# A change to a kernel

A Trainium2 kernel in raw Bass for eight cores. Each change is traced through the code before it is run; then its result is given, and at the end why.

## The inputs

From the reference program:

~~~python
kernel_name = 'mk_seq_postln_d1_jaxref_r8_8a362b'
~~~

The reference program's inputs, by name, type and shape, before any split over the cores:

~~~text
L0_attn_x: float32 [16, 512, 128]
L0_attn_Wq: float32 [128, 128]
L0_attn_bq: float32 [128]
L0_attn_Wk: float32 [128, 128]
L0_attn_bk: float32 [128]
L0_attn_Wv: float32 [128, 128]
L0_attn_bv: float32 [128]
L0_attn_Wo: float32 [128, 128]
L0_attn_bo: float32 [128]
L0_attn_Wks: float32 [128]
L0_attn_bks: float32 []
L0_ffn_gate_w: float32 [8, 128]
L0_ffn_w1: float32 [8, 128, 128]
L0_ffn_w2: float32 [8, 128, 128]
L0_ffn_w3: float32 [8, 128, 128]
L0_ffn_w1s: float32 [1, 128, 128]
L0_ffn_w2s: float32 [1, 128, 128]
L0_ffn_w3s: float32 [1, 128, 128]
~~~

## The kernel

This version passes the check below. Parts that the changes do not touch are left out, as marked.

~~~python
from contextlib import ExitStack
import numpy as np
import concourse.bass as bass
from concourse import mybir
ALU = mybir.AluOpType
ACT = mybir.ActivationFunctionType
F32 = mybir.dt.float32
BF16 = mybir.dt.bfloat16
F32R = mybir.dt.float32r
AX_X = mybir.AxisListType.X
CORES = 8
P = 128
BATCH, T, C = 16, 512, 128
SEQS = BATCH // CORES
HEADS = 16
HS = C // HEADS
KEEP = 64
QB = 64
NBLK = T // QB
NCAND = NBLK - 1
TURNS = SEQS * NBLK
EXPERTS = 8
# ... lines 23 to 28 left out
SCALE = 1.0 / HS ** 0.5
EPS = 1e-5
MASKED = -1e30
KVS = 2 * C + 1
HALVES = 2
SLOTS = HEADS // HALVES
PAIRS = SLOTS // 2
GRP = 4
VW = C + 2 * HS
VRING = 3
KRING = 3
# ... lines 40 to 46 stand in the diff
    r = np.arange(P)[:, None]
    c = np.arange(P)[None, :]
    u = r % QB
    t = {
        "ident": (r == c),
        "before": (r < c),
# ... lines 53 to 58 stand in the diff
        "odd": (r // HS % 2 == np.arange(2)[None, :]),
        "head": (r // HS % SLOTS == np.arange(SLOTS)[None, :]),
    }
    return np.concatenate([np.asarray(t[n], np.float32).reshape(P, w) for n, w in CONST_PARTS], axis=1)
def post_ln_layer(nc, x, x_t, wq_t, bq, w_kvs, b_kvs, wo_t, bo, gate_t, w1, w3, w2, consts, out):
    gate_dram = nc.dram_tensor("gate_dram", (UNITS, EXPERTS, UTOK), F32, kind="Internal").ap()
    with ExitStack() as ctx:
        def sb(name, shape, dt=F32):
            return ctx.enter_context(nc.sbuf_tensor(name, shape, dt))
        def bank(name):
            return ctx.enter_context(nc.psum_tensor(name, [P, 512], F32))
        def sem(name):
            return ctx.enter_context(nc.semaphore(name))
        table = sb("table", [P, sum(w for _, w in CONST_PARTS)])
        at, tables = 0, {}
        for n, w in CONST_PARTS:
            tables[n] = table[:, at:at + w]
            at += w
        ident = tables["ident"]
        ident_bf = sb("ident_bf", [P, P], BF16)
# ... lines 79 to 84 stand in the diff
        wkvs_sb = sb("wkvs_sb", [P, KVS])
        bias_all = sb("bias_all", [P, KVS])
        bias_new = sb("bias_new", [P, KVS])
        wo2 = sb("wo2", [P, 2, C])
        bo_sb = sb("bo_sb", [P, C])
        gate_w = sb("gate_w", [P, EXPERTS])
        w_hi = sb("w_hi", [P, 2, NE, HIDDEN], F32R)
        w_lo = sb("w_lo", [P, 2, NE, HIDDEN], F32R)
# ... lines 93 to 110 stand in the diff
        perm = sb("perm", [P, KEEP])
# ... lines 112 to 118 stand in the diff
        z1 = sb("z1", [P, UNITS, UT, C])
        stats = sb("stats", [P, 2, UT, 6])
        mv = sb("mv", [P, 2, UT, 2])
# ... lines 122 to 126 left out
        x1 = sb("x1", [P, UNITS, UT, C])
# ... lines 128 to 139 left out
        gate_b = [sb("gate_b", [P, EXPERTS, UTOK]),
                  qbd_bf[:].rearrange("p s k j q -> p (s k j q)").bitcast(F32).rearrange("p (e t) -> p e t", e=EXPERTS)]
        n_in = 2 * NE * HIDDEN
        arrivals = gate_b[0][:].rearrange("p e t -> p (e t)")
# ... lines 144 to 150 stand in the diff
        y_sb = xn_sb[:].rearrange("p s t c -> p (s t) c").rearrange("p (u j) c -> p u j c", j=UT)
        bank_a = [bank("bank_a0"), bank("bank_a1")]
        bank_b = [bank("bank_b0"), bank("bank_b1")]
# ... lines 154 to 160 stand in the diff
        gate_out = sem("gate_out")
        gate_in = [sem("gate_in0"), sem("gate_in1")]
        y_out = sem("y_out")
        q_done, kv_done, tp_done, count_done = sem("q_done"), sem("kv_done"), sem("tp_done"), sem("count_done")
        a_done, b_done, o_done, y_done = sem("a_done"), sem("b_done"), sem("o_done"), sem("y_done")
        x1t_done, logit_done, gatet_done = sem("x1t_done"), sem("logit_done"), sem("gatet_done")
# ... lines 167 to 173 stand in the diff
        tables_ready, ones_zeroed = sem("tables_ready"), sem("ones_zeroed")
        qbf_ready, qhi_ready, q_lo_done = sem("qbf_ready"), sem("qhi_ready"), sem("q_lo_done")
        kvs_ready, ties_done, beats_ready = sem("kvs_ready"), sem("ties_done"), sem("beats_ready")
        perm_ready, mask_ready, max_ready = sem("perm_ready"), sem("mask_ready"), sem("max_ready")
        rden_done, attn_ready, z1_ready = sem("rden_done"), sem("attn_ready"), sem("z1_ready")
        stats_done, mv_ready, x1_ready = sem("stats_done"), sem("mv_ready"), sem("x1_ready")
# ... lines 180 to 199 stand in the diff
                eng.wait_ge(s, count)
        def turn_of(i):
            return i % SEQS, i // SEQS
        def cand_of(k):
# ... lines 204 to 211 stand in the diff
            half = TILES // UNITS
            return t // half, half * s + t % half
        def mask_of(s, k):
            return mask0[:] if k == 0 else mask[:, s, k - 1, :]
        def banks_of(n):
            return bank_a if n % 2 == 0 else bank_b
# ... lines 218 to 220 left out
        @block.sync
        def _(sp):
            sp.dma_start(xt_sb[:, 0, :], x_t[0]).then_inc(xt_in[0], 16)
# ... lines 224 to 233 stand in the diff
                sp.wait_ge(gate_out, 16 * u + 16)
                if u == 0:
                    sp.wait_ge(w_lo_ready, len(W_PIECES))
                    sp.wait_ge(wo2_ready, 1)
                else:
                    sp.wait_ge(a_done, HALVES * TURNS)
                for part, e in enumerate((slice(0, GATES_FIRST), slice(GATES_FIRST, EXPERTS))):
                    sp.dma_start(gate_b[u][:, e, :].rearrange("p e t -> p (e t)"),
# ... lines 242 to 244 left out
            for u in range(UNITS):
                sp.wait_ge(y_ready, u + 1)
                for s in range(SEQS):
                    sp.dma_start(out[s].rearrange("(t p) c -> p t c", p=P)[:, half * u:half * (u + 1), :],
                                 y_sb[:, u, half * s:half * (s + 1), :]).then_inc(y_out, 16)
            sp.wait_ge(y_out, 16 * UNITS * SEQS)
        @block.gpsimd
# ... lines 252 to 273 stand in the diff
                pool.tensor_copy(
                    vals[:, s, c % VRING].rearrange("p (r w) -> p r w", w=VW)[:, :, 0:C].rearrange(
                        "p r (g m) -> p r g m", g=GRP)[:, :, :, 0:2 * HS],
                    kvs[:, s, c % 2, C:2 * C].rearrange("p (g r i) -> p r g i", g=GRP, r=2)).then_inc(vals_ready, 1)
            def weigh(i):
                pool.wait_ge(exp_done, HALVES * i + 2)
                e = probs[0:QB, i % 2]
                pool.tensor_tensor(e, e, tables["times"][0:QB, :].unsqueeze(1).to_broadcast([QB, HEADS, QB]),
                                   ALU.mult).then_inc(weighted, 1)
            def inverse_deviation(u, sets, moments_ready, added, ready):
                pool.wait_ge(moments_ready, u + 1)
                pool.tensor_tensor(var[:, sets], mv[:, sets, :, 1], eps[:], ALU.add).then_inc(added, 1)
                pool.wait_ge(added, u + 1)
                pool.tensor_tensor(rstd[:, sets], var[:, sets], minus_half[:], ALU.pow).then_inc(ready, 1)
            def scale_x(n):
# ... lines 289 to 293 left out
                wait(pool, x_lo_ready[n % 2], n // 2)
                pool.tensor_tensor(x_of(n), x1t[:, u, :], gate_b[u][:, ORDER[e], :], ALU.mult).then_inc(xe_ready, 1)
            def lower_x(n):
# ... lines 297 to 322 stand in the diff
                if 0 <= i - W_LO_AT < len(W_PIECES):
                    w, of = W_PIECES[i - W_LO_AT]
                    pool.wait_ge(w_hi_ready, i - W_LO_AT + 1)
                    pool.tensor_tensor(w_lo[:, w, of, :], w_in[:, w, of, :], w_hi[:, w, of, :], ALU.subtract).then_inc(w_lo_ready, 1)
# ... lines 327 to 338 left out
        def _(pe):
            def mm(out_, lhs, rhs, start=True, stop=True):
                return pe.matmul(out_, lhs, rhs, start=start, stop=stop, skip_group_check=True)
            m_read = [q_lo_done, 0]
            def use_bank_m(reader, count_after):
                wait(pe, *m_read)
                m_read[:] = reader, count_after
            def queries(s):
                pe.wait_ge(xt_in[s], 16)
                use_bank_m(q_lo_done, s + 1)
                mm(bank_m[:], wq_sb[:], xt_sb[:, s, :]).then_inc(q_done, 1)
            def project(s, c):
                if c == 1:
                    pe.wait_ge(xt_in[s], 16)
                    mm(bank_kv[s][:, 0:KVS], xt_sb[:, s, 0:P], wkvs_sb[:]).then_inc(kv_done, 1)
                    return
                pe.wait_ge(mask_ready, nth(s, c - 1))
                mm(bank_kv[s][KEEP:P, 0:KVS], xt_sb[:, s, QB * c:QB * (c + 1)], wkvs_sb[:])
                pe.wait_ge(perm_ready, nth(s, c - 1))
                mm(bank_kv[s][0:KEEP, 0:KVS], perm[:], kvs[:, s, (c - 1) % 2, :]).then_inc(kv_done, 1)
# ... lines 359 to 365 stand in the diff
                mm(bank_kv[s][:, 3 * P:4 * P], seen_bf[:], beats[:], stop=False)
                mm(bank_kv[s][:, 3 * P:4 * P], ident_bf[:], future_bf[:], start=False).then_inc(count_done, 1)
# ... lines 368 to 402 stand in the diff
                s, k = turn_of(i)
                c = cand_of(k)
                wait(pe, attn_ready, i)
                pe.wait_ge(vals_ready, nth(s, c))
                pe.wait_ge(exp_done, HALVES * i + 2)
                if k == 0:
                    pe.wait_ge(weighted, s + 1)
                for col in range(2):
                    for r in range(2):
                        for g in range(GRP):
                            rows = slice(32 * g, 32 * g + 32)
                            lhs = ones_pair[:, r, :] if col else vals[:, s, c % VRING, C * r + 32 * g:C * r + 32 * g + 32]
                            h = 4 * g + 2 * r
                            last = mm(bank_o[rows, P * col:P * (col + 1)], lhs,
                                      probs[:, i % 2, h:h + 2, :].rearrange("p h q -> p (h q)"),
                                      start=col == 0 and r == 0, stop=r == 1)
                last.then_inc(o_done, 1)
            def project_out(s, t):
                n = nth_tile(s, t)
                pe.wait_ge(attn_ready, SEQS * (2 * t + 1) + s + 1)
# ... lines 423 to 425 left out
                for h in range(2):
                    last = mm(bank_m[:, 0:C], attn[:, s, h].rearrange("p k q -> p (k q)"), wo2[:, h, :],
                              start=h == 0, stop=h == 1)
                last.then_inc(y_done, 1)
            def turn_x1(u):
                pe.wait_ge(x1_ready, u + 1)
                use_bank_m(x1t_ready, u + 1)
                for t in range(UT):
                    last = pe.transpose(bank_m[:, t * P:(t + 1) * P], x1[:, u, t, :], ident)
                last.then_inc(x1t_done, 1)
            def gate_logits(u):
                use_bank_m(lsub_ready, u + 1)
                for t in range(UT):
                    last = mm(bank_m[:, EXPERTS * t:EXPERTS * (t + 1)], x1t[:, u, t * P:(t + 1) * P], gate_w[:])
                last.then_inc(logit_done, 1)
            def turn_gates(u):
                pe.wait_ge(gate_ready, u + 1)
                use_bank_m(gate_rows_ready, u + 1)
                for t in range(UT):
                    last = pe.transpose(bank_m[0:EXPERTS, t * P:(t + 1) * P], gate[:, t, :], ident)
                last.then_inc(gatet_done, 1)
            def up(n):
                e = ORDER[n % NE]
                if n == 0:
                    pe.wait_ge(max_ready, HALVES * TURNS)
                    pe.wait_ge(w_lo_ready, len(W_PIECES))
                elif n == 1:
                    pe.wait_ge(exp_done, HALVES * TURNS)
# ... lines 454 to 456 left out
                hi, lo = x_hi[:, n % 2, :], x_lo[:, n % 2, :]
                for w, (bank_, done) in enumerate(zip(banks_of(n), (g_done, u_done))):
                    mm(bank_[:], w_hi[:, w, e, :], hi, stop=False)
                    mm(bank_[:], w_hi[:, w, e, :], lo, start=False, stop=False)
                    mm(bank_[:], w_lo[:, w, e, :], hi, start=False).then_inc(done, 1)
            def down(n):
                u, e = n // NE, n % NE
# ... lines 464 to 470 stand in the diff
                if e == NE - 1:
                    last.then_inc(ffn_done, 1)
            pe.wait_ge(wq_in, 16 * N_WQ)
            queries(0)
            pe.wait_ge(wkvs_in, 16)
            for s in range(SEQS):
                project(s, 1)
            pe.wait_ge(table_in, 16)
            turn(0, 1)
            pe.wait_ge(tables_ready, 1)
            for i in range(TURNS + 2):
                s, k = turn_of(i)
                s1, k1 = turn_of(i - 1)
                if 1 <= i and k1 + 2 <= NCAND:
                    turn(s1, k1 + 2)
                if i < TURNS:
                    logits_a(i)
                if i == 0:
                    queries(1)
                if i == 14:
                    turn_gates(0)
                if i < TURNS and k < NCAND:
                    count(s, k + 1)
                if 1 <= i <= TURNS:
# ... lines 495 to 504 stand in the diff
                    turn_x1(0)
                if i == 13:
                    gate_logits(0)
# ... lines 508 to 521 left out
                    turn_gates(1)
        @block.scalar
        def _(act):
# ... lines 525 to 559 stand in the diff
                               bank_b[g][:], ACT.Exp, scale=SCALE).then_inc(exp_done, 1)
            def copy_x1t(u):
                act.wait_ge(x1t_done, u + 1)
                act.wait_ge(kv_done, nth(SEQS - 1, NCAND))
                act.activation(x1t[:, u], bank_m[:], ACT.Copy).then_inc(x1t_ready, 1)
# ... lines 565 to 567 left out
            def copy_gates(u):
                act.wait_ge(gatet_done, u + 1)
                wait(act, gate_out, 16 * u)
# ... lines 571 to 577 stand in the diff
                else:
                    act.wait_ge(x1t_ready, n // NE + 1)
                act.activation(x_hi[:, n % 2, :], x_of(n), ACT.Copy).then_inc(x_hi_ready, 1)
            def tanh(n):
                act.wait_ge(g_done, n + 1)
                if n < 2:
# ... lines 584 to 605 stand in the diff
                    w, of = W_PIECES[i - W_HI_AT]
                    act.wait_ge(weights_in, 16 * N_WEIGHTS)
                    act.activation(w_hi[:, w, of, :], w_in[:, w, of, :], ACT.Copy).then_inc(w_hi_ready, 1)
# ... lines 609 to 623 left out
                    copy_gates(1)
        @block.vector
# ... lines 626 to 631 stand in the diff
            dve.wait_ge(table_in, 16)
            dve.tensor_copy(ident_bf[:], ident)
# ... lines 634 to 655 stand in the diff
                own = kvs[:, s, c % 2, 2 * C:KVS]
# ... lines 657 to 686 stand in the diff
                dve.reciprocal(rden[:].rearrange("p h q -> p (h q)"), bank_o[:, P:2 * P]).then_inc(rden_done, 1)
                dve.wait_ge(rden_done, i + 1)
                if k >= 2 and k % 2 == 0:
                    dve.wait_ge(y_done, nth_tile(s, k // 2 - 1))
                dve.tensor_tensor(attn[:, s, :, k % 2, :], bank_o[:, 0:P].rearrange("p (h q) -> p h q", h=2), rden[:],
                                  ALU.mult).then_inc(attn_ready, 1)
            def residual(s, t):
# ... lines 694 to 698 left out
                dve.tensor_tensor(z1[:, u, j, :], bank_m[:, 0:C], xn_sb[:, s, t, :], ALU.add).then_inc(z1_ready, 1)
            def moments(u, sets, z, summed, ready):
# ... lines 701 to 703 left out
                for t in range(UT):
                    last = dve.bn_aggr(mv[:, sets, t, :], stats[:, sets, t, :])
                last.then_inc(ready, 1)
# ... lines 707 to 709 left out
            def norm1(u):
                dve.wait_ge(rstd_ready, u + 1)
                for t in range(UT):
                    last = dve.tensor_scalar(x1[:, u, t, :], z1[:, u, t, :], mv[:, 0, t, 0:1], rstd[:, 0, t:t + 1],
                                             ALU.subtract, ALU.mult)
                last.then_inc(x1_ready, 1)
            def norm2_moments(u):
                dve.wait_ge(ffn_done, u + 1)
                dve.tensor_tensor(z2[:, u], bank_kv[u][:].rearrange("p (t c) -> p t c", c=C), x1[:, u], ALU.add).then_inc(z2_ready, 1)
                dve.wait_ge(z2_ready, u + 1)
                moments(u, 1, z2[:, u], stats2_done, mv2_ready)
            def norm2(u):
                dve.wait_ge(rstd2_ready, u + 1)
                for t in range(UT):
                    last = dve.tensor_scalar(y_sb[:, u, t, :], z2[:, u, t, :], mv[:, 1, t, 0:1], rstd[:, 1, t:t + 1],
                                             ALU.subtract, ALU.mult)
                last.then_inc(y_ready, 1)
# ... lines 727 to 729 left out
            def gates_shift(u):
                logits = bank_m[:, 0:UT * EXPERTS].rearrange("p (t e) -> p t e", e=EXPERTS)
                dve.wait_ge(logit_done, u + 1)
                dve.tensor_reduce(lmax[:], logits, AX_X, ALU.max).then_inc(gate_step, 1)
                dve.wait_ge(gate_step, GATE_STEPS * u + 1)
                dve.tensor_tensor(lsub[:], logits, lmax[:].unsqueeze(2).to_broadcast(over_e),
                                  ALU.subtract).then_inc(lsub_ready, 1)
# ... lines 737 to 741 left out
            def gates_softmax(u):
# ... lines 743 to 745 left out
                gate_chain(u, dve.tensor_tensor(score[:], lexp[:], linv[:].unsqueeze(2).to_broadcast(over_e), ALU.mult), 4)
                other, own = pairs_of_scores()
                gate_chain(u, dve.tensor_tensor(equal[:], other, own, ALU.is_equal), 5)
                ee = equal[:].rearrange("p t e f -> p t (e f)")
                gate_chain(u, dve.tensor_tensor(ee, ee, tables["lower8"].unsqueeze(1).to_broadcast(
                    [P, UT, EXPERTS ** 2]), ALU.mult), 6)
            def gates_choose(u):
                other, own = pairs_of_scores()
                gate_chain(u, dve.tensor_tensor(better[:], other, own, ALU.is_gt), 7)
                gate_chain(u, dve.tensor_tensor(better[:], better[:], equal[:], ALU.add), 8)
                gate_chain(u, dve.tensor_reduce(rank8[:], better[:], AX_X, ALU.add), 9)
# ... lines 757 to 764 stand in the diff
                gated = tanh_g[:, n % 2]
                bank_of_g, bank_of_u = banks_of(n)
                dve.scalar_tensor_tensor(gated, gated, 1.0, bank_of_g[:], ALU.add, ALU.mult).then_inc(gated_done, 1)
                dve.wait_ge(u_done, n + 1)
                dve.wait_ge(gated_done, n + 1)
                dve.scalar_tensor_tensor(hid[:, n % 2, :], gated, 0.5, bank_of_u[:], ALU.mult, ALU.mult).then_inc(hid_ready, 1)
# ... lines 771 to 808 stand in the diff
                    last.then_inc(wo2_ready, 1)
                if i == 11:
# ... lines 811 to 819 left out
            normalise(TURNS - 1)
# ... lines 821 to 863 left out
    for core in range(CORES):
# ... lines 865 to 872 left out
~~~

## The check

Each version is built for the chip and then run in the instruction-level simulator with its race detector on. The run must end, and the outputs must be finite and agree with the reference within bounds. A version can fail by a data race, a semaphore race, a deadlock, NaN or inf, wrong values, a read of memory that it has not written, or a refusal by the build. The simulator fills memory that was never written with NaN and refuses most reads of bytes that still belong to an earlier tile. The race detector takes semaphore waits and drains, with what follows from them, as order. Queue order serves between TensorE's matmuls and transposes, except in the row-tile case below; on another engine it does not order a compute instruction's write after an earlier compute instruction's read, whatever the distance. It also counts as data races, when nothing orders them, two engines on one PSUM bank and 32-partition quadrant, reads included; two matmuls from different row tiles of one tiling mode into one bank and quadrant; and two Pool instructions in which different Q7 cores both read or both write the same 16 partitions, the cores being counted from each operand's start partition. A wait on an engine's compute instruction covers its earlier compute instructions. Most reads of SBUF or PSUM bytes last written under another tensor's name are refused, padding included.

## Change 1, to the kernel above

~~~diff
--- before.py
+++ after.py
@@ -40,7 +40,8 @@
 SHARED = EXPERTS
 ORDER = [SHARED] + list(range(EXPERTS))
 N_UP = UNITS * NE
-CONST_PARTS = [("ident", P), ("before", P), ("seen", P), ("future", P), ("future0", P),
+BIG = -MASKED
+CONST_PARTS = [("ident", P), ("before", P), ("seen", P), ("future", P), ("future0", P), ("minus_same", P),
                ("slot", KEEP), ("times", QB), ("lower8", EXPERTS * EXPERTS), ("head", SLOTS),
                ("odd", 2)]
 def shape_constants():
@@ -53,6 +54,7 @@
         "seen": (r < KEEP) | (r - KEEP <= c % QB),
         "future": KEEP * (c - KEEP > u),
         "future0": (c > u),
+        "minus_same": -1 * (u == c % QB),
         "slot": np.broadcast_to(P - 1 - np.arange(KEEP), (P, KEEP)),
         "times": np.where(np.arange(QB)[None, :] == r, KEEP - np.arange(QB)[None, :], 1),
         "lower8": np.broadcast_to(np.tril(np.ones((EXPERTS, EXPERTS)), -1).reshape(1, -1), (P, EXPERTS ** 2)),
@@ -79,6 +81,8 @@
         negid_bf = sb("negid_bf", [P, P], BF16)
         seen_bf = sb("seen_bf", [P, P], BF16)
         future_bf = sb("future_bf", [P, P], BF16)
+        minus_same_bf = sb("minus_same_bf", [P, P], BF16)
+        too_many = sb("too_many", [P, 1])
         ones_pair = sb("ones_pair", [P, 2, 32])
         wq_sb = sb("wq_sb", [P, C])
         bq_sb = sb("bq_sb", [P, 1])
@@ -93,18 +97,15 @@
         w2_sb = sb("w2_sb", [P, NE, C])
         xt_sb = sb("xt_sb", [P, SEQS, T])
         xn_sb = sb("xn_sb", [P, SEQS, TILES, C])
-        q_hi = sb("q_hi", [P, SEQS, T], F32R)
-        q_lo = sb("q_lo", [P, SEQS, T], F32R)
+        q_hl = sb("q_hl", [P, SEQS, NBLK, 2, QB], F32R)
         q_bf = sb("q_bf", [P, SEQS, T], BF16)
-        qbd_hi = sb("qbd_hi", [P, SEQS, NBLK, SLOTS, QB], F32R)
-        qbd_lo = sb("qbd_lo", [P, SEQS, NBLK, SLOTS, QB], F32R)
+        qbd_hl = sb("qbd_hl", [P, SEQS, NBLK, 2, SLOTS, QB], F32R)
         qbd_bf = sb("qbd_bf", [P, SEQS, NBLK, SLOTS, QB], BF16)
         kvs = sb("kvs", [P, SEQS, 2, KVS])
         vals = sb("vals", [P, SEQS, VRING, 2 * VW])
-        kt = sb("kt", [P, HALVES, P])
-        kt_hi = sb("kt_hi", [P, SEQS, KRING, HALVES, P], F32R)
-        kt_lo = sb("kt_lo", [P, SEQS, KRING, HALVES, P], F32R)
-        kt_bf = sb("kt_bf", [P, SEQS, KRING, HALVES, P], BF16)
+        kt_hi = sb("kt_hi", [P, SEQS, KRING, P], F32R)
+        kt_lo = sb("kt_lo", [P, SEQS, KRING, P], F32R)
+        kt_bf = sb("kt_bf", [P, SEQS, KRING, P], BF16)
         ties = sb("ties", [P, P])
         beats = sb("beats", [P, P], BF16)
         wins = sb("wins", [P, 1])
@@ -112,7 +113,7 @@
         mask0 = sb("mask0", [P, P], BF16)
         mask = sb("mask", [P, SEQS, NCAND, P], BF16)
         rowmax = sb("rowmax", [P, 2, HALVES, PAIRS])
-        maxmask = sb("maxmask", [P, HALVES, PAIRS, P], BF16)
+        maxmask = sb("maxmask", [P, 2, HALVES, PAIRS, P], BF16)
         probs = sb("probs", [P, 2, HEADS, QB])
         rden = sb("rden", [P, 2, QB])
         attn = sb("attn", [P, SEQS, 2, 2, QB])
@@ -144,7 +145,8 @@
         w_in = arrivals[:, 0:n_in].rearrange("p (w e h) -> p w e h", w=2, e=NE)
         wo_in = arrivals[:, n_in:n_in + C]
         xe = sb("xe", [P, 2, UTOK])
-        x_hi, x_lo = q_hi, q_lo
+        halves_of_x = q_hl[:].rearrange("p s k v q -> p s (k v q)").rearrange("p s (w t) -> p s w t", w=2)
+        x_hi, x_lo = halves_of_x[:, :, 0, :], halves_of_x[:, :, 1, :]
         tanh_g = probs[:, 0].rearrange("p h q -> p (h q)").rearrange("p (b t) -> p b t", t=UTOK)
         hid = probs[:, 1].rearrange("p h q -> p (h q)").rearrange("p (b t) -> p b t", t=UTOK)
         z2 = z1
@@ -154,7 +156,8 @@
         bank_kv = [bank("bank_kv0"), bank("bank_kv1")]
         bank_o = bank("bank_o")
         bank_m = bank("bank_m")
-        wq_in, wkvs_in, bias_in = sem("wq_in"), sem("wkvs_in"), sem("bias_in")
+        wq_in, wkvs_in, bias_in, late_bias_in = sem("wq_in"), sem("wkvs_in"), sem("bias_in"), sem("late_bias_in")
+        spread_bf_in, spread_hl_in = [sem("spread_bf_in0"), sem("spread_bf_in1")], [sem("spread_hl_in0"), sem("spread_hl_in1")]
         table_in, weights_in = sem("table_in"), sem("weights_in")
         xt_in = [sem(f"xt_in{s}") for s in range(SEQS)]
         xn_in = sem("xn_in")
@@ -167,7 +170,7 @@
         g_done, u_done, ffn_done = sem("g_done"), sem("u_done"), sem("ffn_done")
         q_ready, kt_ready, exp_done = sem("q_ready"), sem("kt_ready"), sem("exp_done")
         qlo_ready, maxmask_ready = sem("qlo_ready"), sem("maxmask_ready")
-        dve_maxmask_ready = sem("dve_maxmask_ready")
+        qbd_zeroed = sem("qbd_zeroed")
         x1t_ready, lexp_ready, gate_rows_ready = sem("x1t_ready"), sem("lexp_ready"), sem("gate_rows_ready")
         tanh_done, x_hi_ready, w_hi_ready = sem("tanh_done"), sem("x_hi_ready"), sem("w_hi_ready")
         wo2_ready = sem("wo2_ready")
@@ -180,20 +183,20 @@
         gate_step, lsub_ready, gate_ready = sem("gate_step"), sem("lsub_ready"), sem("gate_ready")
         gated_done, hid_ready, x_lo_ready = sem("gated_done"), sem("hid_ready"), [sem("x_lo_ready0"), sem("x_lo_ready1")]
         z2_ready, stats2_done, mv2_ready, y_ready = sem("z2_ready"), sem("stats2_done"), sem("mv2_ready"), sem("y_ready")
-        half_set, vals_zeroed, kt_zeroed = sem("half_set"), sem("vals_zeroed"), sem("kt_zeroed")
-        kt_lo_ready, vals_ready = sem("kt_lo_ready"), sem("vals_ready")
+        half_set, vals_zeroed = sem("half_set"), sem("vals_zeroed")
+        kt_lo_ready, kt_hi_ready, vals_ready = sem("kt_lo_ready"), sem("kt_hi_ready"), sem("vals_ready")
         weighted, res_ready, w_lo_ready = sem("weighted"), sem("res_ready"), sem("w_lo_ready")
         var_done, rstd_ready = sem("var_done"), sem("rstd_ready")
         var2_done, rstd2_ready, xe_ready = sem("var2_done"), sem("rstd2_ready"), sem("xe_ready")
-        N_WQ, N_WEIGHTS = 2, 7
+        N_WQ, N_WEIGHTS = 2, 5
         GATES_FIRST = 2
         HALF_ROWS = [slice(P // HALVES * g, P // HALVES * (g + 1)) for g in range(HALVES)]
-        ACT_PAIRS = [PAIRS, PAIRS - 2]
         FIRST = 2
-        N_SPREADS = SEQS * (NBLK - FIRST + 1)
+        SPREAD = 16 * HEADS
+        ZEROING = 3
         W_PIECE = NE // 3
         W_PIECES = [(w, slice(e, e + W_PIECE)) for w in range(2) for e in range(0, NE, W_PIECE)]
-        W_HI_AT, W_LO_AT = 4, 5
+        W_HI_AT, W_LO_AT = 7, 8
         BY_POOL = (6,)
         def wait(eng, s, count):
             if count > 0:
@@ -204,8 +207,8 @@
             return max(k, 1)
         def nth(s, c):
             return SEQS * (c - 1) + s + 1
-        def nth_spread(s, k):
-            return SEQS * max(k - FIRST + 1, 0) + s + 1
+        def head_rows(h):
+            return slice(HS * h, HS * (h + 1))
         def nth_tile(s, t):
             return SEQS * t + s + 1
         def place(s, t):
@@ -224,10 +227,22 @@
             sp.dma_start(wkvs_sb[:], w_kvs).then_inc(wkvs_in, 16)
             sp.dma_start(table[:], consts).then_inc(table_in, 16)
             sp.dma_start(xt_sb[:, 1, :], x_t[1]).then_inc(xt_in[1], 16)
-            for dst, src in [(w_in[:, 0], w1), (w_in[:, 1], w3), (w2_sb[:], w2), (wo_in, wo_t), (gate_w[:], gate_t)]:
-                sp.dma_start(dst, src).then_inc(weights_in, 16)
             for s in range(SEQS):
                 sp.dma_start(xn_sb[:, s], x[s].rearrange("(t p) c -> p t c", p=P)).then_inc(xn_in, 16)
+            sp.wait_ge(qbd_zeroed, ZEROING)
+            for s in range(SEQS):
+                sp.wait_ge(q_ready, s + 1)
+                for h in range(HEADS):
+                    sp.dma_start(qbd_bf[head_rows(h), s, FIRST:NBLK, h % SLOTS, :],
+                                 q_bf[head_rows(h), s, FIRST * QB:T].rearrange("p (k q) -> p k q", q=QB)
+                                 ).then_inc(spread_bf_in[s], 16)
+                sp.wait_ge(q_lo_done, s + 1)
+                for h in range(HEADS):
+                    sp.dma_start(qbd_hl[head_rows(h), s, FIRST:NBLK, :, h % SLOTS, :].rearrange("p k v q -> p (k v) q").bitcast(F32),
+                                 q_hl[head_rows(h), s, FIRST:NBLK].rearrange("p k v q -> p (k v) q").bitcast(F32)
+                                 ).then_inc(spread_hl_in[s], 16)
+            for dst, src in [(wo_in, wo_t), (gate_w[:], gate_t), (w_in[:, 0], w1), (w_in[:, 1], w3), (w2_sb[:], w2)]:
+                sp.dma_start(dst, src).then_inc(weights_in, 16)
             for u in range(UNITS):
                 sp.wait_ge(gate_rows_ready, u + 1)
                 sp.dma_start(gate_dram[u], gate_rows[:]).then_inc(gate_out, 16)
@@ -252,22 +267,30 @@
         def _(pool):
             pool.memset(minus_half[:], -0.5).then_inc(half_set, 1)
             pool.memset(eps[:], EPS).then_inc(half_set, 1)
-            pool.memset(kt_bf[:], 0.0).then_inc(kt_zeroed, 1)
-            pool.memset(kt_hi[:].bitcast(F32), 0.0).then_inc(kt_zeroed, 1)
-            pool.memset(kt[:], 0.0).then_inc(kt_zeroed, 1)
+            pool.memset(too_many[:], -(KEEP - 0.5) * BIG).then_inc(half_set, 1)
             pool.memset(vals[:], 0.0).then_inc(vals_zeroed, 1)
-            pool.wait_ge(half_set, 2)
+            pool.memset(qbd_hl[:, 0, FIRST:NBLK].bitcast(F32), 0.0).then_inc(qbd_zeroed, 1)
+            pool.memset(qbd_hl[:, 1, FIRST:NBLK - 3].bitcast(F32), 0.0).then_inc(qbd_zeroed, 1)
+            pool.wait_ge(half_set, 3)
             pool.wait_ge(vals_zeroed, 1)
-            pool.wait_ge(kt_zeroed, 3)
-            def spread(src, dst, s, blocks, done):
-                shape = [P, blocks.stop - blocks.start, SLOTS, QB]
+            def spread_lo(s):
+                shape = [P, FIRST, SLOTS, QB]
                 pool.tensor_tensor(
-                    dst[:, s, blocks],
-                    src[:, s].rearrange("p (k q) -> p k q", q=QB)[:, blocks].unsqueeze(2).to_broadcast(shape),
-                    tables["head"].unsqueeze(1).unsqueeze(3).to_broadcast(shape), ALU.mult).then_inc(done, 1)
-            def split_keys(s, c):
-                pool.wait_ge(kt_ready, nth(s, c))
-                pool.tensor_tensor(kt_lo[:, s, c % KRING], kt[:], kt_hi[:, s, c % KRING], ALU.subtract).then_inc(kt_lo_ready, 1)
+                    qbd_hl[:, s, 0:FIRST, 1], q_hl[:, s, 0:FIRST, 1].unsqueeze(2).to_broadcast(shape),
+                    tables["head"].unsqueeze(1).unsqueeze(3).to_broadcast(shape), ALU.mult).then_inc(qlo_ready, 1)
+            def chosen(s, c):
+                pool.wait_ge(beats_ready, nth(s, c))
+                wait(pool, kv_done, nth(s, c) - 1 if c > 1 else s)
+                pool.tensor_scalar(perm[:], tables["slot"], wins[:], None, ALU.is_equal).then_inc(perm_ready, 1)
+            def max_less_mask(i):
+                s, k = turn_of(i)
+                if k > 0:
+                    pool.wait_ge(mask_ready, nth(s, k))
+                for g in range(HALVES):
+                    pool.wait_ge(max_ready, HALVES * i + g + 1)
+                    wait(pool, b_done, HALVES * (i - 2) + g + 1 if i > 1 else 0)
+                    pool.tensor_tensor(maxmask[:, i % 2, g], rowmax[:, i % 2, g].unsqueeze(2).to_broadcast([P, PAIRS, P]),
+                                       mask_of(s, k).unsqueeze(1).to_broadcast([P, PAIRS, P]), ALU.add).then_inc(maxmask_ready, 1)
             def spread_values(s, c):
                 pool.wait_ge(kvs_ready, nth(s, c))
                 wait(pool, o_done, SEQS * (c - VRING) + s + 1 if c > VRING else 0)
@@ -297,26 +320,25 @@
                 pool.wait_ge(x_hi_ready, n + 1)
                 pool.tensor_tensor(x_lo[:, n % 2, :], x_of(n), x_hi[:, n % 2, :], ALU.subtract).then_inc(x_lo_ready[n % 2], 1)
             pool.wait_ge(table_in, 16)
-            for s in range(SEQS):
+            def begin(s):
                 pool.wait_ge(q_lo_done, s + 1)
-                spread(q_lo, qbd_lo, s, slice(0, FIRST), qlo_ready)
-                split_keys(s, 1)
+                spread_lo(s)
                 spread_values(s, 1)
+            begin(0)
             for i in range(TURNS + 2):
                 s, k = turn_of(i)
+                if i < TURNS and k < NCAND:
+                    chosen(s, k + 1)
+                if i == 1:
+                    begin(1)
+                if 1 <= i and turn_of(i - 1)[1] + 2 <= NCAND:
+                    spread_values(turn_of(i - 1)[0], turn_of(i - 1)[1] + 2)
                 if i in (1, 2):
                     weigh(i - 1)
-                if 1 <= i and turn_of(i - 1)[1] + 2 <= NCAND:
-                    s1, k1 = turn_of(i - 1)
-                    split_keys(s1, k1 + 2)
-                    spread_values(s1, k1 + 2)
-                if i < TURNS and k + FIRST < NBLK:
-                    blocks = slice(k + FIRST, k + FIRST + 1)
-                    pool.wait_ge(qbf_ready, nth_spread(SEQS - 1, 0))
-                    spread(q_bf, qbd_bf, s, blocks, qbf_ready)
-                    spread(q_lo, qbd_lo, s, blocks, qlo_ready)
+                if i < TURNS:
+                    max_less_mask(i)
                 if i in (3, 4):
-                    pool.wait_ge(weights_in, 16 * N_WEIGHTS)
+                    pool.wait_ge(late_bias_in, 32)
                     pool.wait_ge(xn_in, 16 * SEQS)
                     pool.tensor_tensor(xn_sb[:, i - 3], xn_sb[:, i - 3], bo_sb[:].unsqueeze(1).to_broadcast([P, TILES, C]),
                                        ALU.add).then_inc(res_ready, 1)
@@ -359,7 +381,7 @@
             def turn(s, c):
                 pe.wait_ge(kvs_ready, nth(s, c))
                 pe.transpose(bank_kv[s][:, 3 * P:4 * P], kvs[:, s, c % 2, 2 * C:KVS].to_broadcast([P, P]), ident)
-                use_bank_m(kt_ready, nth(s, c))
+                use_bank_m(kt_lo_ready, nth(s, c))
                 pe.transpose(bank_m[:, 0:P], kvs[:, s, c % 2, 0:C], ident).then_inc(tp_done, 1)
             def count(s, c):
                 pe.wait_ge(beats_ready, nth(s, c))
@@ -368,35 +390,47 @@
             def logits_a(i):
                 s, k = turn_of(i)
                 c = cand_of(k)
-                pe.wait_ge(qbf_ready, nth_spread(s, k))
+                if k < FIRST:
+                    pe.wait_ge(qbf_ready, s + 1)
+                else:
+                    pe.wait_ge(spread_bf_in[s], SPREAD)
                 pe.wait_ge(kt_ready, nth(s, c))
                 if k > 0:
                     pe.wait_ge(mask_ready, nth(s, k))
                 for g in range(HALVES):
                     wait(pe, max_ready, HALVES * (i - 1) + g + 1 if i else 0)
-                    mm(bank_a[g][:], ident_bf[:], mask_of(s, k).unsqueeze(1).to_broadcast([P, PAIRS, P]), stop=False)
-                    for p in range(PAIRS):
+                    rows = HALF_ROWS[g]
+                    mm(bank_a[g][:], minus_same_bf[rows, :], mask_of(s, k)[rows, :].unsqueeze(1).to_broadcast([P // HALVES, PAIRS, P]),
+                       stop=False)
+                for p in range(PAIRS):
+                    for g in range(HALVES):
+                        rows = HALF_ROWS[g]
                         last = mm(bank_a[g][:, p * P:(p + 1) * P],
-                                  qbd_bf[:, s, k, 2 * p:2 * p + 2, :].rearrange("p h q -> p (h q)"),
-                                  kt_bf[:, s, c % KRING, g], start=False, stop=p == PAIRS - 1)
-                    last.then_inc(a_done, 1)
+                                  qbd_bf[rows, s, k, 2 * p:2 * p + 2, :].rearrange("p h q -> p (h q)"),
+                                  kt_bf[rows, s, c % KRING, :], start=False, stop=p == PAIRS - 1)
+                        if p == PAIRS - 1:
+                            last.then_inc(a_done, 1)
             def logits_b(i):
                 s, k = turn_of(i)
                 c = cand_of(k)
-                pe.wait_ge(qhi_ready, nth_spread(s, k))
-                pe.wait_ge(qlo_ready, nth_spread(s, k))
+                if k < FIRST:
+                    pe.wait_ge(qhi_ready, s + 1)
+                    pe.wait_ge(qlo_ready, s + 1)
+                else:
+                    pe.wait_ge(spread_hl_in[s], SPREAD)
                 pe.wait_ge(kt_lo_ready, nth(s, c))
+                for n, (k_, v) in enumerate(((kt_hi, 0), (kt_hi, 1), (kt_lo, 0))):
+                    for g in range(HALVES):
+                        if n == 0:
+                            wait(pe, exp_done, HALVES * (i - 1) + g + 1 if i else 0)
+                        rows = HALF_ROWS[g]
+                        mm(bank_b[g][:], k_[rows, s, c % KRING, :], qbd_hl[rows, s, k, v].rearrange("p h q -> p (h q)"),
+                           start=n == 0, stop=False)
                 for g in range(HALVES):
-                    wait(pe, exp_done, HALVES * (i - 1) + g + 1 if i else 0)
-                    for n, (k_, q_) in enumerate(((kt_hi, qbd_hi), (kt_hi, qbd_lo), (kt_lo, qbd_hi))):
-                        mm(bank_b[g][:], k_[:, s, c % KRING, g], q_[:, s, k].rearrange("p h q -> p (h q)"),
-                           start=n == 0, stop=False)
                     pe.wait_ge(maxmask_ready, HALVES * i + g + 1)
-                    if g == 1:
-                        pe.wait_ge(dve_maxmask_ready, i + 1)
                     for p in range(PAIRS):
                         last = mm(bank_b[g][:, p * P:(p + 1) * P],
-                                  maxmask[:, g, p], negid_bf[:],
+                                  maxmask[:, i % 2, g, p], negid_bf[:],
                                   start=False, stop=p == PAIRS - 1)
                     last.then_inc(b_done, 1)
             def values(i):
@@ -464,7 +498,7 @@
                 pe.wait_ge(hid_ready, n + 1)
                 if e == 0:
                     pe.wait_ge(mask_ready, nth(SEQS - 1, NCAND))
-                    pe.wait_ge(kt_ready, nth(SEQS - 1, NCAND))
+                    pe.wait_ge(kt_lo_ready, nth(SEQS - 1, NCAND))
                 for t in range(UT):
                     last = mm(bank_kv[u][:, t * C:(t + 1) * C], hid[:, n % 2, t * P:(t + 1) * P], w2_sb[:, ORDER[e], :],
                               start=e == 0 and t == 0, stop=e == NE - 1)
@@ -495,10 +529,10 @@
                     logits_b(i - 1)
                 if i >= 4 and turn_of(i - 4)[1] % 2 == 1:
                     project_out(turn_of(i - 4)[0], turn_of(i - 4)[1] // 2)
+                if i == 0:
+                    turn(1, 1)
                 if i < TURNS and k + 2 <= NCAND:
                     project(s, k + 2)
-                if i == 0:
-                    turn(1, 1)
                 if i >= TURNS:
                     up(i - TURNS)
                 if i == 12:
@@ -525,35 +559,26 @@
             act.dma_start(wq_sb[:], wq_t).then_inc(wq_in, 16)
             act.dma_start(bq_sb[:], bq).then_inc(wq_in, 16)
             act.dma_start(bias_all[:], b_kvs.to_broadcast([P, KVS])).then_inc(bias_in, 16)
-            act.dma_start(bias_new[KEEP:P, :], b_kvs.to_broadcast([P - KEEP, KVS])).then_inc(weights_in, 16)
-            act.dma_start(bo_sb[:], bo.to_broadcast([P, C])).then_inc(weights_in, 16)
-            act.wait_ge(half_set, 2)
+            act.dma_start(bias_new[KEEP:P, :], b_kvs.to_broadcast([P - KEEP, KVS])).then_inc(late_bias_in, 16)
+            act.dma_start(bo_sb[:], bo.to_broadcast([P, C])).then_inc(late_bias_in, 16)
+            act.wait_ge(half_set, 3)
             act.activation(warm[:], eps[:], ACT.Exp)
             act.wait_ge(wq_in, 16 * N_WQ)
             def queries(s):
                 act.wait_ge(q_done, s + 1)
                 act.activation(q_bf[:, s], bank_m[:], ACT.Identity, bias=bq_sb[:])
-                act.activation(q_hi[:, s], bank_m[:], ACT.Identity, bias=bq_sb[:]).then_inc(q_ready, 1)
+                act.activation(q_hl[:, s, :, 0, :], bank_m[:].rearrange("p (k q) -> p k q", q=QB), ACT.Identity,
+                               bias=bq_sb[:]).then_inc(q_ready, 1)
             def keys(s, c):
                 act.wait_ge(tp_done, nth(s, c))
-                wait(act, kt_lo_ready, nth(s, c) - 1)
                 if c > KRING:
                     act.wait_ge(b_done, HALVES * (SEQS * (c - KRING) + s + 1))
-                if (s, c) == (0, 1):
-                    act.wait_ge(kt_zeroed, 3)
-                for g, rows in enumerate(HALF_ROWS):
-                    act.activation(kt_bf[rows, s, c % KRING, g], bank_m[rows, 0:P], ACT.Copy)
-                    act.activation(kt_hi[rows, s, c % KRING, g], bank_m[rows, 0:P], ACT.Copy)
-                    last = act.activation(kt[rows, g], bank_m[rows, 0:P], ACT.Copy)
-                last.then_inc(kt_ready, 1)
-            def max_less_mask(i, g):
-                s, k = turn_of(i)
-                act.wait_ge(max_ready, HALVES * i + g + 1)
-                wait(act, b_done, HALVES * (i - 1) + g + 1 if i else 0)
-                for p in range(ACT_PAIRS[g]):
-                    last = act.activation(maxmask[:, g, p], mask_of(s, k), ACT.Identity,
-                                          bias=rowmax[:, i % 2, g, p:p + 1], scale=-1.0)
-                last.then_inc(maxmask_ready, 1)
+                act.activation(kt_hi[:, s, c % KRING, :], bank_m[:, 0:P], ACT.Copy).then_inc(kt_hi_ready, 1)
+                act.activation(kt_bf[:, s, c % KRING, :], bank_m[:, 0:P], ACT.Copy).then_inc(kt_ready, 1)
+            def masks(s, c):
+                act.wait_ge(count_done, nth(s, c))
+                act.activation(mask[:, s, c - 1, :], bank_kv[s][:, 3 * P:4 * P], ACT.Relu, bias=too_many[:],
+                               scale=BIG).then_inc(mask_ready, 1)
             def exps(i, g):
                 act.wait_ge(b_done, HALVES * i + g + 1)
                 act.activation(probs[:, i % 2, SLOTS * g:SLOTS * (g + 1)].rearrange("p h q -> p (h q)"),
@@ -571,7 +596,10 @@
                 act.activation(gate_rows[:], bank_m[0:EXPERTS, :], ACT.Copy).then_inc(gate_rows_ready, 1)
             def upper_x(n):
                 if n < 2:
-                    act.wait_ge(qhi_ready, N_SPREADS)
+                    act.wait_ge(qhi_ready, SEQS)
+                    act.wait_ge(qlo_ready, SEQS)
+                    act.wait_ge(spread_hl_in[n], SPREAD)
+                    act.wait_ge(b_done, HALVES * SEQS * FIRST)
                 wait(act, u_done, n - 1)
                 if n % NE:
                     act.wait_ge(xe_ready, n - n // NE)
@@ -584,22 +612,23 @@
                     act.wait_ge(o_done, TURNS - 1)
                 wait(act, hid_ready, n - 1)
                 act.activation(tanh_g[:, n % 2], banks_of(n)[0][:], ACT.Tanh, scale=0.5).then_inc(tanh_done, 1)
-            for s in range(SEQS):
-                queries(s)
-                keys(s, 1)
+            queries(0)
+            keys(0, 1)
+            queries(1)
             for i in range(TURNS + 1):
                 if 1 <= i and turn_of(i - 1)[1] + 2 <= NCAND:
                     keys(turn_of(i - 1)[0], turn_of(i - 1)[1] + 2)
                 if i == 14:
                     copy_gates(0)
+                if i < TURNS and turn_of(i)[1] < NCAND:
+                    masks(turn_of(i)[0], turn_of(i)[1] + 1)
+                if i == 0:
+                    keys(1, 1)
                 for g in range(HALVES):
                     if i >= 1:
                         exps(i - 1, g)
                 if i == 13:
                     exp_gates(0)
-                for g in range(HALVES):
-                    if i < TURNS:
-                        max_less_mask(i, g)
                 if i == 12:
                     copy_x1t(0)
                 if 0 <= i - W_HI_AT < len(W_PIECES):
@@ -626,6 +655,8 @@
         def _(dve):
             dve.memset(ones_pair[:], 0.0).then_inc(ones_zeroed, 1)
             dve.memset(bias_new[0:KEEP, :], 0.0)
+            dve.memset(qbd_bf[:, :, FIRST:NBLK].rearrange("p s k h q -> p s (k h q)").bitcast(F32), 0.0)
+            dve.memset(qbd_hl[:, 1, NBLK - 3:NBLK].bitcast(F32), 0.0).then_inc(qbd_zeroed, 1)
             dve.wait_ge(ones_zeroed, 1)
             for r in range(2):
                 dve.memset(ones_pair[:, r, 2 * HS * r:2 * HS * (r + 1)], 1.0)
@@ -634,22 +665,32 @@
             dve.tensor_scalar(negid_bf[:], ident, -1.0, None, ALU.mult)
             dve.tensor_copy(seen_bf[:], tables["seen"])
             dve.tensor_copy(future_bf[:], tables["future"])
-            dve.tensor_scalar(mask0[:], tables["future0"], MASKED, None, ALU.mult).then_inc(tables_ready, 1)
-            def spread(src, dst, s, blocks, done):
-                from_ = src[:, s].rearrange("p (k q) -> p k q", q=QB)[:, blocks]
-                shape = [P, blocks.stop - blocks.start, SLOTS, QB]
-                dve.tensor_tensor(dst[:, s, blocks], from_.unsqueeze(2).to_broadcast(shape),
+            dve.tensor_copy(minus_same_bf[:], tables["minus_same"])
+            dve.tensor_scalar(mask0[:], tables["future0"], BIG, None, ALU.mult).then_inc(tables_ready, 1)
+            def spread(from_, to, done):
+                shape = [P, FIRST, SLOTS, QB]
+                dve.tensor_tensor(to, from_.unsqueeze(2).to_broadcast(shape),
                                   tables["head"].unsqueeze(1).unsqueeze(3).to_broadcast(shape), ALU.mult).then_inc(done, 1)
+            def spread_bf(s):
+                spread(q_bf[:, s, 0:FIRST * QB].rearrange("p (k q) -> p k q", q=QB), qbd_bf[:, s, 0:FIRST], qbf_ready)
+            def spread_hi(s):
+                spread(q_hl[:, s, 0:FIRST, 0], qbd_hl[:, s, 0:FIRST, 0], qhi_ready)
             def split_q(s):
                 dve.wait_ge(q_ready, s + 1)
-                dve.scalar_tensor_tensor(q_lo[:, s], bank_m[:], bq_sb[:], q_hi[:, s], ALU.add, ALU.subtract).then_inc(q_lo_done, 1)
+                dve.scalar_tensor_tensor(q_hl[:, s, :, 1, :], bank_m[:].rearrange("p (k q) -> p k q", q=QB), bq_sb[:],
+                                         q_hl[:, s, :, 0, :], ALU.add, ALU.subtract).then_inc(q_lo_done, 1)
+            def split_keys(s, c):
+                dve.wait_ge(kt_hi_ready, nth(s, c))
+                dve.wait_ge(kt_ready, nth(s, c))
+                dve.tensor_tensor(kt_lo[:, s, c % KRING, :], bank_m[:, 0:P], kt_hi[:, s, c % KRING, :],
+                                  ALU.subtract).then_inc(kt_lo_ready, 1)
             def candidates(s, c):
                 dve.wait_ge(kv_done, nth(s, c))
                 if c > 2:
                     dve.wait_ge(vals_ready, nth(s, c - 2))
                 bias = bias_all if c == 1 else bias_new
                 if c == 2 and s == 0:
-                    dve.wait_ge(weights_in, 16 * N_WEIGHTS)
+                    dve.wait_ge(late_bias_in, 32)
                 dve.tensor_tensor(kvs[:, s, c % 2, :], bank_kv[s][:, 0:KVS], bias[:], ALU.add).then_inc(kvs_ready, 1)
             def ranks(s, c):
                 dve.wait_ge(tp_done, nth(s, c))
@@ -657,30 +698,16 @@
                 others = bank_kv[s][:, 3 * P:4 * P]
                 dve.scalar_tensor_tensor(ties[:], others, own, tables["before"], ALU.is_equal, ALU.mult).then_inc(ties_done, 1)
                 dve.wait_ge(ties_done, nth(s, c))
+                if c < NCAND:
+                    wait(dve, perm_ready, nth(s, c) - 1)
                 dve.scalar_tensor_tensor(beats[:], others, own, ties[:], ALU.is_lt, ALU.add,
                                          accum_out=wins[:]).then_inc(beats_ready, 1)
-                if c < NCAND:
-                    dve.wait_ge(beats_ready, nth(s, c))
-                    dve.tensor_scalar(perm[:], tables["slot"], wins[:], None, ALU.is_equal).then_inc(perm_ready, 1)
-            def masks(s, c):
-                dve.wait_ge(count_done, nth(s, c))
-                dve.tensor_scalar(mask[:, s, c - 1, :], bank_kv[s][:, 3 * P:4 * P], KEEP - 0.5, MASKED,
-                                  ALU.is_ge, ALU.mult).then_inc(mask_ready, 1)
             def maxima(i):
                 wait(dve, maxmask_ready, HALVES * (i - 1))
-                wait(dve, dve_maxmask_ready, i - 1)
                 for g in range(HALVES):
                     dve.wait_ge(a_done, HALVES * i + g + 1)
                     dve.tensor_reduce(rowmax[:, i % 2, g], bank_a[g][:].rearrange("p (a j) -> p a j", a=PAIRS),
                                       AX_X, ALU.max).then_inc(max_ready, 1)
-            def max_less_mask(i):
-                s, k = turn_of(i)
-                dve.wait_ge(max_ready, HALVES * (i + 1))
-                wait(dve, b_done, HALVES * i)
-                for p in range(ACT_PAIRS[1], PAIRS):
-                    last = dve.tensor_scalar(maxmask[:, 1, p], mask_of(s, k), -1.0, rowmax[:, i % 2, 1, p:p + 1],
-                                              ALU.mult, ALU.add)
-                last.then_inc(dve_maxmask_ready, 1)
             def normalise(i):
                 s, k = turn_of(i)
                 dve.wait_ge(o_done, i + 1)
@@ -757,8 +784,6 @@
                 dve.scalar_tensor_tensor(gate[:], rank8[:], 1.5, score[:], ALU.is_lt, ALU.mult).then_inc(gate_ready, 1)
             def lower_x(n):
                 dve.wait_ge(x_hi_ready, n + 1)
-                if n < 2:
-                    dve.wait_ge(qlo_ready, N_SPREADS)
                 dve.tensor_tensor(x_lo[:, n % 2, :], x_of(n), x_hi[:, n % 2, :], ALU.subtract).then_inc(x_lo_ready[n % 2], 1)
             def hidden(n):
                 dve.wait_ge(tanh_done, n + 1)
@@ -771,38 +796,36 @@
             dve.wait_ge(bias_in, 16)
             candidates(0, 1)
             split_q(0)
-            spread(q_bf, qbd_bf, 0, slice(0, FIRST), qbf_ready)
+            spread_bf(0)
+            split_keys(0, 1)
             candidates(1, 1)
-            spread(q_hi, qbd_hi, 0, slice(0, FIRST), qhi_ready)
+            spread_hi(0)
             for i in range(TURNS + 2):
                 s, k = turn_of(i)
                 if i < TURNS and k < NCAND:
                     ranks(s, k + 1)
-                if i < TURNS:
-                    maxima(i)
-                if i < TURNS and k < NCAND:
-                    masks(s, k + 1)
-                if i == 12:
-                    norm1(0)
-                if i == 13:
-                    gates_shift(0)
+                if 1 <= i and turn_of(i - 1)[1] + 2 <= NCAND:
+                    split_keys(turn_of(i - 1)[0], turn_of(i - 1)[1] + 2)
                 if i > TURNS:
                     lower_x(2)
                 if i >= 3:
                     normalise(i - 3)
                 if i < TURNS:
-                    max_less_mask(i)
+                    maxima(i)
+                if i == 12:
+                    norm1(0)
+                if i == 13:
+                    gates_shift(0)
+                if i == 0:
+                    split_q(1)
+                    spread_bf(1)
+                    split_keys(1, 1)
+                    spread_hi(1)
                 if i < TURNS and k + 2 <= NCAND:
                     candidates(s, k + 2)
                 if i >= 4 and turn_of(i - 4)[1] % 2 == 1:
                     residual(turn_of(i - 4)[0], turn_of(i - 4)[1] // 2)
-                if i == 0:
-                    split_q(1)
-                    spread(q_bf, qbd_bf, 1, slice(0, FIRST), qbf_ready)
-                    spread(q_hi, qbd_hi, 1, slice(0, FIRST), qhi_ready)
-                if i < TURNS and k + FIRST < NBLK:
-                    spread(q_hi, qbd_hi, s, slice(k + FIRST, k + FIRST + 1), qhi_ready)
-                if i == 4:
+                if i == 5:
                     dve.wait_ge(weights_in, 16 * N_WEIGHTS)
                     for h in range(2):
                         last = dve.tensor_scalar(wo2[:, h, :], wo_in, tables["odd"][:, h:h + 1], None, ALU.mult)
~~~

### Trace

1. The hunks in order.
   - Constants: adds `BIG` and `minus_same`, with buffers `minus_same_bf` and `too_many`.
   - `q_hi`/`q_lo` merge into `q_hl`, and `qbd_hi`/`qbd_lo` into `qbd_hl`.
   - `kt` goes; `kt_hi`, `kt_lo` and `kt_bf` lose HALVES; `maxmask` gains a ring of 2.
   - `x_hi`/`x_lo` become views of `q_hl`.
   - New semaphores: `late_bias_in`, `spread_bf_in`, `spread_hl_in`, `qbd_zeroed`, `kt_hi_ready`. `dve_maxmask_ready` and `kt_zeroed` go.
   - SP: 64 spread DMAs, with the weights moved later.
   - Pool: takes `chosen` and `max_less_mask`, and loses `split_keys`.
   - PE: 64-row matmuls in `logits_a` and `logits_b`; `turn(1, 1)` moves.
   - ACT: takes `masks` and new `keys`.
   - DVE: takes `split_keys`, loses `perm`, `masks` and `max_less_mask`; its loop is reordered.

2. Mask values. `masks` computes Relu(1e30·count − 63.5e30). Count 63 gives 0; count 64 gives 0.5e30; the largest count, below 200, stays under 2e32. All are finite in bf16. `minus_same` folds rows m%64 of one half into 128 outputs, so both halves of the mask must agree. `seen` depends on `c % QB`, and `future` and `future0` on `u`, so they do. The sign flip is matched by `rowmax` plus mask through `negid_bf`. Values hold.

3. Row tiles. Rows 0:64 write only `bank_a[0]`/`bank_b[0]`, rows 64:128 only `bank_a[1]`/`bank_b[1]`. Could two row tiles of one mode share a bank? The later `maxmask` matmuls use all 128 rows, a different mode. The `a_done` increments come from two row tiles; the Trainium skill (TensorE) says matmuls start and complete in program order. Closed.

4. Spread DMAs. Zeroing: Pool clears s=0 blocks 2..7 and s=1 blocks 2..4; DVE clears `qbd_bf` and then s=1 blocks 5..7. Increments total 2+1 = `ZEROING` 3. Each s gets 16 DMAs × 16 = 256 = `SPREAD`, and every waiter asks for the full 256. The `(k v)` merge is legal: the k step is twice the v step. Source bytes are covered by `q_ready` and `q_lo_done`. Blocks 0..1 are filled by DVE and Pool under `qbf_ready`, `qhi_ready` and `qlo_ready`. Every block has a writer.

5. `x_hi` over `q_hl`. `x_hi` for n=0 covers blocks 0..3 of s=0, `x_lo` blocks 4..7. `upper_x` waits `qhi_ready` 2, `qlo_ready` 2 and `spread_hl_in[n]` 256. `lower_x` waits `x_hi_ready`, so it inherits these. The removed `qlo_ready` wait is replaced.

6. Start-up, for a cycle. PE: `turn(0,1)` after `q_lo_done` 1; `queries(1)` after `kt_lo_ready` 1; `turn(1,1)` after `q_lo_done` 2. ACT: `queries(0)`, `keys(0,1)`, `queries(1)`, `masks(0,1)`, `keys(1,1)`. DVE at i=0: `ranks(0,1)`, `maxima(0)`, `split_q(1)`, `split_keys(1,1)`, `candidates(0,2)`. Pool's `chosen(0,1)` needs only `beats_ready` 1. `project(0,2)` needs `mask_ready` 1 and `perm_ready` 1, both available. No cycle. `bank_m` readers are chained: ACT reads, then DVE waits `kt_hi_ready` and `kt_ready`, then PE waits `kt_lo_ready`.

7. `perm`, rewritten by Pool. The n-th `chosen` waits only `kv_done` n−1, yet the previous `perm` is read by the project that raises `kv_done` to n+1. Does anything else order it? `chosen` waits `beats_ready` n, which DVE raises after `candidates` of the previous trip waited `kv_done` n+1. For n=2, `candidates(0,2)` waits `kv_done` 3. For those reads it is closed through DVE; at n=13, `candidates(1,7)` waited 14.

8. `beats` is one buffer: DVE writes it in `ranks`, PE reads it in `count`. Formerly DVE's `masks` did `dve.wait_ge(count_done, nth(s, c))` each trip, ordering the next `ranks` after that read. That wait is now on ACT. What orders it now? In `ranks`, `wait(dve, perm_ready, nth(s, c) - 1)` concerns Pool and does not cover PE's `count`. On trips with k+2 ≤ 7, `candidates(s, k + 2)` waits `kv_done` from a `project` queued on PE after `count`: at i=0, count(0,1) precedes project(0,2), and DVE waits `kv_done` 3. At i=11, `candidates(1,7)` waits 14, after count(1,6). So `ranks` at i=1..12 is covered.

9. The last pair. At i=12, s=0, k=6: k+2 = 8 > 7, so no `candidates`. DVE at i=12 runs `ranks(0,7)`, `split_keys(1,7)`, `normalise(9)`, `maxima(12)`, `norm1(0)`; at i=13 it begins with `ranks(1,7)`, which writes `beats`. PE at i=12 runs `turn(1,7)`, `logits_a(12)`, then `count(0,7)`, which reads `beats`.

10. Each DVE wait between on another engine is tested against `count(0,7)`.
   - `tp_done` 14 is raised by `turn(1,7)`, before `count(0,7)`.
   - `kt_hi_ready`/`kt_ready` 14 come from ACT `keys(1,7)`, ahead of `masks(0,7)` on ACT.
   - `o_done` 10, and `y_done` 4 from the `project_out` of PE trip 11, come from earlier turns.
   - `a_done` 25 and 26 come from `logits_a(12)`, ahead of the count.
   - `maxmask_ready` 22 is turn 10.
   - `rstd_ready` 1 comes from Pool. Even placed late in trip 12, Pool has waited only `mask_ready` 11, `max_ready` 26 and `b_done` 22.
   - `perm_ready` is skipped, since c = `NCAND`.

   None follows `count(0,7)`. DVE's left-out lines near i == 11 are not shown; no printed line supplies the order. The write of `beats` by `ranks(1,7)` is unordered with the PE read.

11. `wins` has the same shape: `ranks(1,7)` writes it while Pool's `chosen(0,7)` reads it, with no `perm_ready` 13 wait. This one hangs on where Pool's left-out `inverse_deviation` call sits, since `rstd_ready` could cover it.

12. `maxmask` reuse: Pool waits `b_done` of turn i−2 before refilling slot i%2. `rowmax` slot i%2: `maxima(i)` waits `maxmask_ready` 2(i−1), which is turn i−2. Both close. `late_bias_in` 32 and `weights_in` 80 match their DMA counts.

13. Weighing. Start-up, values, zeroing and spreads hold. The moved `count_done` wait leaves `beats` unprotected on the one trip without `candidates`, i=12 to 13. A detector that goes by semaphore order would report it whatever the timing; `wins` is a possible second. The forecast is a data race on `beats` between DVE `ranks(1,7)` and PE `count(0,7)`.

Verdict before the run: it fails with a data race (chance of passing: 12 in 100).

### Result

The version failed with a data race.

~~~text
RaceCondition: Single-core race (core 0)
WRITE(beats) without proper synchronization with prior op READ(beats) which is PE instruction #533, but this WRITE is only synchronized with PE instructions through #532.
Prior Instruction I-1202 :  PE Matmult wait:S[beats_ready]>=13 out=[dt.float32@bank_kv0_set+384:[[512, 128], [1, 128]]] in=[dt.bfloat16@beats_set:[[128, 128], [1, 128]], dt.bfloat16@seen_bf_set:[[128, 128], [1, 128]]] start_tensor_calc=True stop_tensor_calc=False tile_size=(128, 128) tile_position=(0, 0) 
Current Instruction I-2361 : DVE TensorScalarPtr wait:S[ties_done]>=14 out=[dt.bfloat16@beats_set:[[128, 128], [1, 128]], dt.float32@wins_set:[[1, 128], [1, 1]]] in=[dt.float32@bank_kv1_set+384:[[512, 128], [1, 128]], dt.float32@kvs_set+1027:[[1028, 128], [1, 1]], dt.float32@ties_set:[[128, 128], [1, 128]]] op0=AluOpType.is_lt reverse0=False op1=AluOpType.add reverse1=False apply_transpose=False is_tensor_scalar_addr=False is_scalar_tensor_tensor=True is_tensor_tensor_scan=False negate_second_output=False  update:S[beats_ready]++1
~~~

## Trying a fix

Step 10 found this fault: PE #533, the `seen_bf` matmul of `count(0,7)` waiting `beats_ready` 13, against I-2361 in `ranks(1,7)`, with PE known only through #532. `ranks` needs `count_done` directly. Step 11's `wins` gap needs `perm_ready` 13, so its `c < NCAND` guard goes too.

~~~diff
--- before.py
+++ after.py
@@ -699,6 +699,6 @@
                 dve.scalar_tensor_tensor(ties[:], others, own, tables["before"], ALU.is_equal, ALU.mult).then_inc(ties_done, 1)
                 dve.wait_ge(ties_done, nth(s, c))
-                if c < NCAND:
-                    wait(dve, perm_ready, nth(s, c) - 1)
+                wait(dve, count_done, nth(s, c) - 1)
+                wait(dve, perm_ready, nth(s, c) - 1)
                 dve.scalar_tensor_tensor(beats[:], others, own, ties[:], ALU.is_lt, ALU.add,
                                          accum_out=wins[:]).then_inc(beats_ready, 1)
~~~

Each `ranks` now follows the previous pair's read of `beats` on PE and of `wins` on Pool; `ranks(1,7)` asks 13 of both semaphores. No cycle is seen: `count(0,7)` and `chosen(0,7)` need `beats_ready` 13, raised a trip earlier. Both semaphores gain one per pair. The remaining risk is a later fault in the feed-forward tail, which reuses `q_hl` and `qbd_bf`, or wrong values; the first run stopped before those could show. Chance of passing: 77 in 100.

The patched version passed the check.

The run confirms that semaphore order before the write of `beats` cures the race; the patched version was not run on a chip. Only the pair after `count(0,7)` lacked that order, so on earlier pairs the new wait repeats it. The `perm_ready` half was not tested alone, and whether the `wins` gap was real rests on left-out Pool lines. DVE now holds the write of `beats` in `ranks(1,7)` until that count ends; a second `beats` buffer would be another mend for `beats`, not tried here.

## Why change 1 failed

The deciding rule comes from the check: a write needs semaphore order after another engine's read. Before the change, `dve.wait_ge(count_done, nth(s, c))` in DVE's own `masks` gave that order on every trip. The Trainium skill's overview calls unsynchronised access to one memory by two engines a real hazard, so a chip is exposed too; whether its timing would hit it is not run.

The trace in hindsight. The forecast was right, and by the real cause. Steps 8 to 10 decided it, naming the very pair.

Step 10 is false where it says Pool "has waited only `mask_ready` 11, `max_ready` 26 and `b_done` 22": late in trip 12 Pool has also waited `beats_ready` 13 and `kv_done` 12 in `chosen(0,7)`, `kvs_ready` 14 and `o_done` 10 in `spread_values(1,7)`, and `w_hi_ready` 5. None lies behind `count(0,7)`.

Step 13 is false in "the one trip without `candidates`": trips 12 to 17 have none; only trip 12 is followed by a `ranks`.

Steps 10 and 11 lean on left-out lines. Step 10's reading of `o_done` 10 also needs the place of `values(9)` in PE's loop, which is left out. The failing run settles all of these for `beats`, since DVE knew PE only through #532, but not the `wins` doubt of step 11; the patched version waits `perm_ready` 13 there, so it passes whichever way that doubt falls.

To carry over. When a wait moves with its block to another engine, list every buffer whose reuse it ordered on the old engine, and test the trips near the end where a guarded call such as `candidates` no longer supplies the order.
